# A change to a kernel

A Trainium2 kernel in Tile for eight cores. Each change is traced through the code before it is run; then its result is given, and at the end why.

## The inputs

From the reference program:

~~~python
kernel_name = 'mk_hybrid_d1_jaxref_r8_02353d'
~~~

The reference program's inputs, by name, type and shape, before any split over the cores:

~~~text
L0_attn_a_u: bfloat16 [16, 256, 128]
L0_attn_a_A_log: bfloat16 [64]
L0_attn_a_D: bfloat16 [128]
L0_attn_a_C_re: bfloat16 [128, 64]
L0_attn_a_C_im: bfloat16 [128, 64]
L0_attn_a_log_dt: bfloat16 [128]
L0_attn_b_W_attn: bfloat16 [768, 128]
L0_attn_b_W_proj: bfloat16 [128, 512]
L0_ffn_Wg: bfloat16 [128, 8]
L0_ffn_bg: bfloat16 [8]
L0_ffn_W1: bfloat16 [8, 128, 256]
L0_ffn_b1: bfloat16 [8, 256]
L0_ffn_W2: bfloat16 [8, 256, 128]
L0_ffn_b2: bfloat16 [8, 128]
~~~

## The kernel

This version passes the check below.

~~~python
import math
import ml_dtypes
import numpy as np
import concourse.bass as bass
import concourse.tile as tile
from concourse import mybir
BF = mybir.dt.bfloat16
F32 = mybir.dt.float32
U32 = mybir.dt.uint32
ACT = mybir.ActivationFunctionType
ALU = mybir.AluOpType
AX = mybir.AxisListType
PE = mybir.EngineType.PE
ENG = mybir.EngineType
bf16 = ml_dtypes.bfloat16
def input_shard_spec():
    return {"L0_attn_a_u": (("core_a", "core_b", "hbm"), None, None)}
def _tables():
    k = np.arange(256)[:, None].astype(np.float64)
    l = np.arange(256)[None, :].astype(np.float64)
    ang = (2 * k + 1) * (2 * l + 1) * np.pi / 1024
    sym = np.stack([np.cos(ang), np.sin(ang)], 0)
    cs = sym.transpose(1, 0, 2).reshape(128, 2, 2, 256)
    th = (2 * k + 1) * l * np.pi / 512
    fk = np.stack([np.cos(th), np.sin(th)], 0) / 256.0
    fk = fk.reshape(2, 128, 2, 256).transpose(3, 0, 2, 1)
    fk = fk.reshape(32, 8, 4, 128).transpose(0, 2, 1, 3).reshape(32, 8 * 512)
    fk = np.tile(fk[None], (4, 1, 1)).reshape(128, 8 * 512)
    p = np.arange(128)
    bm = (p[:, None] // 32 == np.arange(4)[None, :]).astype(np.float64)
    io8 = np.broadcast_to(np.arange(8.0)[None], (128, 8))
    hm = ((p[:, None] // 8) % 8 == np.arange(8)[None, :]).astype(np.float64)
    f32 = np.concatenate([bm, io8, hm], 1).astype(np.float32)
    ident = np.eye(128)
    q = np.arange(64)
    triq = (q[None, :] >= (p[:, None] % 64)).astype(np.float64)
    om = np.zeros((128, 4, 32))
    for j in range(4):
        om[:, j, 8 * j:8 * j + 8] = 1
    lo = (p < 64).astype(np.float64)[:, None, None]
    bfc = np.concatenate([ident, triq, om.reshape(128, 128), (om * lo).reshape(128, 128),
                          (om * (1 - lo)).reshape(128, 128)], 1).astype(bf16)
    return cs.reshape(128, 1024).astype(bf16), fk.astype(bf16), f32, bfc
def kernel(tc: tile.TileContext, ins: dict, outs: list) -> None:
    nc = tc.nc
    out = outs[0]
    x_in = ins["L0_attn_a_u"]
    cs_np, fk_np, f32_np, bfc_np = _tables()
    cs_d = nc.inline_tensor(cs_np, name="cs_tab")
    fk_d = nc.inline_tensor(fk_np, name="fk_tab")
    f32_d = nc.inline_tensor(f32_np, name="f32_tab")
    bfc_d = nc.inline_tensor(bfc_np, name="bfc_tab")
    with tc.sbuf_pool(name="const", bufs=1) as cp, tc.sbuf_pool(name="work", bufs=1) as wp:
        alog = cp.tile([128, 1], BF, name="alog")
        for h, q in enumerate((nc.scalar, nc.gpsimd)):
            q.dma_start(alog[64 * h:64 * h + 64, :], ins["L0_attn_a_A_log"][:].unsqueeze(1))
        ldt = cp.tile([128, 128], BF, name="ldt")
        nc.sync.dma_start(ldt[:], ins["L0_attn_a_log_dt"][:].partition_broadcast(128))
        nc.scalar.preload_act_table_set("natural_log_exp_and_others")
        xx = cp.tile([128, 2, 2, 128], BF, name="xx")
        nc.sync.dma_start(xx[:].rearrange("p b c m -> p b (c m)"), x_in.rearrange("b (p c) m -> p b (c m)", c=2))
        x = [xx[:, b] for b in range(2)]
        cdup = cp.tile([128, 2, 64], BF, name="cdup")
        nc.scalar.dma_start(cdup[:], ins["L0_attn_a_C_re"][:, :].unsqueeze(1).to_broadcast([128, 2, 64]))
        bfc = cp.tile([128, 576], BF, name="bfc")
        nc.sync.dma_start(bfc[:], bfc_d[:, :])
        ident = bfc[:, 0:128]
        mz = bfc[:, 128:192]
        om = bfc[:, 192:320].rearrange("p (j c) -> p j c", j=4)
        omz = [bfc[:, 320 + 128 * z:448 + 128 * z].rearrange("p (j c) -> p j c", j=4) for z in range(2)]
        cs = cp.tile([128, 2, 2, 256], BF, name="cs")
        nc.scalar.dma_start(cs[:], cs_d[:, :].rearrange("p (l c k) -> p l c k", l=2, c=2))
        fk = cp.tile([128, 4, 8, 128], BF, name="fk")
        fkv = fk_d[:, :].rearrange("p (c b k) -> p c b k", b=8, c=4)
        nc.sync.dma_start(fk[:, 2:4], fkv[:, 2:4])
        f32c = cp.tile([128, 20], F32, name="f32c")
        nc.scalar.dma_start(f32c[:], f32_d[:, :])
        bm = f32c[:, 0:4]
        io8 = f32c[:, 4:12]
        hm = f32c[:, 12:20]
        nc.sync.dma_start(fk[:, 0:2], fkv[:, 0:2])
        dbc = cp.tile([128, 128], BF, name="dbc")
        nc.sync.dma_start(dbc[:], ins["L0_attn_a_D"][:].partition_broadcast(128))
        wa = cp.tile([128, 6, 128], BF, name="wa")
        nc.sync.dma_start(wa[:], ins["L0_attn_b_W_attn"].rearrange("(s o) c -> o s c", o=128))
        wpr = cp.tile([128, 4, 128], BF, name="wpr")
        nc.sync.dma_start(wpr[:], ins["L0_attn_b_W_proj"].rearrange("c (s k) -> c s k", s=4))
        wgr = cp.tile([128, 8], BF, name="wgr")
        nc.sync.dma_start(wgr[:], ins["L0_ffn_Wg"][:, :])
        wgb = cp.tile([128, 8], BF, name="wgb")
        nc.sync.dma_start(wgb[:], ins["L0_ffn_Wg"][127, :].partition_broadcast(128))
        wg = cp.tile([128, 2, 8], BF, name="wg")
        nc.gpsimd.memset(wg[:, 1, :], 0.0)
        nc.sync.dma_start(wg[127:128, 0, :], ins["L0_ffn_bg"][:].unsqueeze(0))
        w1r = cp.tile([128, 8, 256], BF, name="w1r")
        nc.sync.dma_start(w1r[0:127], ins["L0_ffn_W1"][:, 0:127, :].rearrange("e d h -> d e h"))
        w1l = cp.tile([128, 8, 256], BF, name="w1l")
        nc.sync.dma_start(w1l[:], ins["L0_ffn_W1"][:, 127, :].partition_broadcast(128))
        w1 = cp.tile([128, 8, 256], BF, name="w1")
        nc.sync.dma_start(w1[127:128], ins["L0_ffn_b1"][:, :].unsqueeze(0))
        w2 = cp.tile([128, 16, 128], BF, name="w2")
        nc.sync.dma_start(w2[:], ins["L0_ffn_W2"].rearrange("e (c p) d -> p (e c) d", p=128))
        b2 = cp.tile([8, 128], BF, name="b2")
        nc.sync.dma_start(b2[:], ins["L0_ffn_b2"][:, :])
        jv = wp.tile([128, 40], F32, name="jv")
        nc.gpsimd.iota(jv[:, 0:32], [[-8, 32]], base=0, channel_multiplier=0, allow_small_or_imprecise_dtypes=True)
        nc.gpsimd.iota(jv[:, 32:40], [[-1, 8]], base=0, channel_multiplier=0, allow_small_or_imprecise_dtypes=True)
        eps = wp.tile([128, 1], F32, name="eps")
        nc.vector.memset(eps[:], 1e-5)
        warm = wp.tile([128, 512], BF, name="warm")
        nc.vector.memset(warm[:], 0.0)
        kd = wp.tile([128, 8, 4, 32], BF, name="kd")
        nc.vector.memset(kd[:, :, :, 16:32], 0.0)
        kz = [wp.tile([128, 8, 2, 128], BF, name="kz%d" % b) for b in range(2)]
        vmt = [wp.tile([128, 2, 544], BF, name="vm%d" % b) for b in range(2)]
        vzt = [wp.tile([128, 2, 544], BF, name="vz%d" % b) for b in range(2)]
        vm, vz = ([t_[:, :, 0:512].rearrange("p t (j x) -> p t j x", j=4) for t_ in tt] for tt in (vmt, vzt))
        xnc = {n: wp.tile([128, 2, 128], BF, name=n + "xn") for n in ("m1a", "m1b", "m2a", "m2b")}
        def ln_bn(src, pfx):
            st = wp.tile([128, 2, 6], F32, name=pfx + "st")
            for t in range(2):
                nc.vector.bn_stats(st[:, t, :], src[:, t, :])
            return st
        def ln_aggr(st, pfx):
            mv = wp.tile([128, 2, 2], F32, name=pfx + "mv")
            for t in range(2):
                nc.vector.bn_aggr(mv[:, t, :], st[:, t, :])
            return mv
        def ln_stats(src, pfx):
            return ln_aggr(ln_bn(src, pfx), pfx)
        def ln_rstd(mv, pfx):
            rs = wp.tile([128, 2], F32, name=pfx + "rs")
            nc.scalar.activation(rs[:], mv[:, :, 1], ACT.Ln, bias=eps[:])
            nc.scalar.activation(rs[:], rs[:], ACT.Exp, scale=-0.5)
            return rs
        mhalf = wp.tile([128, 2], F32, name="mhalf")
        nc.vector.memset(mhalf[:], -0.5)
        def pool_rstd(mv, pfx):
            rs = wp.tile([128, 2], F32, name=pfx + "rs")
            nc.gpsimd.tensor_scalar(rs[:], mv[:, :, 1], 1e-5, None, ALU.add)
            nc.gpsimd.tensor_tensor(rs[:], rs[:], mhalf[:], ALU.pow)
            return rs
        def ln_apply(eng, src, dst, mv, rs, m=128):
            for t in range(2):
                eng.tensor_scalar(dst[:, t, 0:m], src[:, t, 0:m], mv[:, t, 0:1], rs[:, t:t + 1],
                                  ALU.subtract, ALU.mult)
        def layernorm(src, dst, pfx, m=128):
            mv = ln_stats(src, pfx)
            ln_apply(nc.vector, src, dst, mv, ln_rstd(mv, pfx), m)
        k1 = wp.tile([128, 4, 128], BF, name="k1")
        x1 = [wp.tile([128, 2, 128], F32, name="x1_%d" % b) for b in range(2)]
        wat = wp.tile([128, 6, 128], BF, name="wat")
        wpt = wp.tile([128, 4, 128], BF, name="wpt")
        with tc.psum_pool(name="ps_k", bufs=1) as pk, tc.manual_schedule(engines={PE, ENG.DVE, ENG.Activation, ENG.Pool}):
            kf = pk.tile([128, 4, 128], F32, name="kf")
            def heat(n):
                for _ in range(n):
                    nc.tensor.matmul(kf[:].rearrange("p a b -> p (a b)"), lhsT=warm[:, 0:128], rhs=warm[:],
                                     start=True, stop=True)
            heat(8)
            nega = wp.tile([128, 1], F32, name="nega")
            dtg = wp.tile([128, 16, 4], F32, name="dtg")
            for h in range(2):
                ps = slice(64 * h, 64 * h + 64)
                nc.scalar.activation(dtg[ps], ldt[ps, :].rearrange("p (mi g) -> p g mi", mi=4)[:, 16 * h:16 * h + 16, :],
                                     ACT.Exp)
            nc.scalar.activation(nega[:], alog[:], ACT.Exp)
            ar1 = wp.tile([128, 64, 32], F32, name="ar1")
            ar2 = wp.tile([128, 64, 8], F32, name="ar2")
            dtf = dtg[:].rearrange("p g m -> p (g m)").unsqueeze(2)
            e1 = wp.tile([128, 16, 128], BF, name="e1")
            e2 = wp.tile([128, 64, 8], BF, name="e2")
            e2c = wp.tile([128, 16, 4, 8], BF, name="e2c")
            u = wp.tile([128, 2, 2, 128], BF, name="u")
            def ar1_part(eng, q):
                s = slice(16 * q, 16 * q + 16)
                eng.tensor_tensor(ar1[:, s, :], dtf[:, s].to_broadcast([128, 16, 32]),
                                  jv[:, 0:32].unsqueeze(1).to_broadcast([128, 16, 32]), ALU.mult)
            def e1_part(q):
                nc.scalar.activation(e1[:].rearrange("p g x -> p (g x)")[:, 512 * q:512 * q + 512],
                                     ar1[:, 16 * q:16 * q + 16, :].rearrange("p s a -> p (s a)"), ACT.Exp, scale=nega[:])
            ar1_part(nc.vector, 0)
            nc.gpsimd.tensor_tensor(ar2[:], dtf.to_broadcast([128, 64, 8]),
                                    jv[:, 32:40].unsqueeze(1).to_broadcast([128, 64, 8]), ALU.mult)
            ar1_part(nc.gpsimd, 2)
            ar1_part(nc.gpsimd, 3)
            e1_part(0)
            ar1_part(nc.vector, 1)
            e1_part(1)
            nc.scalar.activation(e2[:], ar2[:], ACT.Exp, scale=nega[:])
            e1_part(2)
            e1_part(3)
            ct0 = pk.tile([128, 128], BF, name="tpw")
            nc.tensor.transpose(ct0[:], cdup[:].rearrange("p h n -> p (h n)"), ident)
            heat(8)
            cts = wp.tile([128, 16, 4], BF, name="cts")
            for h in range(2):
                ps = slice(64 * h, 64 * h + 64)
                nc.vector.tensor_copy(cts[ps], ct0[ps, :].rearrange("p (mi g) -> p g mi", mi=4)[:, 16 * h:16 * h + 16, :])
            mvs = [ln_stats(x[b], "l%d" % b) for b in range(2)]
            nc.vector.tensor_tensor(e2c[:].rearrange("p g m b -> p (g m) b"), e2[:],
                                    cts[:].rearrange("p g m -> p (g m)").unsqueeze(2).to_broadcast([128, 64, 8]), ALU.mult)
            rss = [pool_rstd(mvs[b], "l%d" % b) for b in range(2)]
            ln_apply(nc.vector, x[0], u[:, 0], mvs[0], rss[0])
            for tl in xnc.values():
                nc.gpsimd.memset(tl[:, :, 127:128], 1.0)
            for b in range(2):
                for tl in (kz[b], vmt[b], vzt[b]):
                    nc.gpsimd.memset(tl[:], 0.0)
            ub = wp.tile([128, 2, 4, 128], BF, name="ub")
            def fwd(b):
                up = pk.tile([128, 4, 128], F32, name="up%d" % b)
                for c in range(4):
                    for lc in range(2):
                        nc.tensor.matmul(up[:, c], lhsT=cs[:, lc, c // 2, (c % 2)::2],
                                         rhs=u[:, b, lc, :], start=(lc == 0), stop=(lc == 1))
                nc.scalar.copy(ub[:, b], up[:])
            for h in range(2):
                ps = slice(64 * h, 64 * h + 64)
                kp = pk.tile([128, 16, 4, 8], F32, name="kp", bufs=2)
                for g in range(16):
                    nc.tensor.matmul(kp[:, g].rearrange("p m b -> p (m b)"), lhsT=e1[ps, g, :],
                                     rhs=e2c[ps, g].rearrange("p m b -> p (m b)"), start=True, stop=True)
                if h == 0:
                    nc.vector.tensor_tensor(kd[:, :, :, 0:16].rearrange("p b m g -> p g m b"), kp[:],
                                            bm.unsqueeze(1).unsqueeze(3).to_broadcast([128, 16, 4, 8]), ALU.mult)
                else:
                    for m in range(4):
                        ps = slice(32 * m, 32 * m + 32)
                        nc.scalar.copy(kd[ps, :, m, 16:32].rearrange("p b g -> p g b"), kp[ps, :, m, :])
            fwd(0)
            ln_apply(nc.vector, x[1], u[:, 1], mvs[1], rss[1])
            wgd = wp.tile([128, 8], F32, name="wgd")
            pa = [wp.tile([128, 4, 128], BF, name="pa%d" % b) for b in range(2)]
            pb = [wp.tile([128, 4, 128], BF, name="pb%d" % b) for b in range(2)]
            yy = [wp.tile([128, 4, 128], BF, name="yy%d" % b) for b in range(2)]
            dbw = wp.tile([128, 128], F32, name="dbw")
            nc.vector.tensor_scalar(dbw[:], dbc[:], 1.0 / 256, None, ALU.mult)
            kfc = [pk.tile([128, 128], F32, name="kp", bufs=2) for _ in range(2)]
            for c in (2, 3, 0, 1):
                dst = kf[:, c, :] if c > 1 else kfc[c][:]
                for b in range(8):
                    nc.tensor.matmul(dst, lhsT=fk[:, c, b, :], rhs=kd[:, b].rearrange("p m g -> p (m g)"),
                                     start=(b == 0), stop=(b == 7))
                if c == 3:
                    nc.scalar.copy(k1[:, 2:4, :], kf[:, 2:4, :])
                    fwd(1)
                    b = 0
                    nc.vector.tensor_tensor(pa[b][:, 2:4], ub[:, b, 2:4], k1[:, 2:4], ALU.mult)
                    nc.vector.tensor_tensor(pb[b][:, 0:2], ub[:, b, 0:2], k1[:, 2:4], ALU.mult)
                if c < 2:
                    nc.vector.tensor_tensor(k1[:, c, :], kfc[c][:], dbw[:], ALU.add)
            wps = pk.tile([128, 4, 128], F32, name="up0")
            wpv = wps[:].rearrange("p a b -> p (a b)").bitcast(BF)
            wps2 = pk.tile([128, 4, 128], BF, name="tpw")
            for s in range(6):
                nc.tensor.transpose(wpv[:, 128 * s:128 * s + 128], wa[:, s, :], ident)
            for s in range(4):
                nc.tensor.transpose(wps2[:, s, :], wpr[:, s, :], ident)
            nc.scalar.copy(wat[:], wpv[:, 0:768].rearrange("p (s c) -> p s c", s=6))
            nc.scalar.copy(wpt[:], wps2[:])
            yps = []
            for b in range(2):
                yp = pk.tile([128, 2, 128], F32, name="yp%d" % b)
                yps.append(yp)
                nc.vector.tensor_tensor(pa[b][:, 0:2], ub[:, b, 0:2], k1[:, 0:2], ALU.mult)
                if b == 0:
                    nc.vector.tensor_tensor(yy[b][:, 0:2], pa[b][:, 0:2], pa[b][:, 2:4], ALU.subtract)
                nc.vector.tensor_tensor(pb[b][:, 2:4], ub[:, b, 2:4], k1[:, 0:2], ALU.mult)
                if b == 0:
                    nc.vector.tensor_tensor(yy[b][:, 2:4], pb[b][:, 0:2], pb[b][:, 2:4], ALU.add)
                if b:
                    nc.vector.tensor_tensor(pa[b][:, 2:4], ub[:, b, 2:4], k1[:, 2:4], ALU.mult)
                    nc.vector.tensor_tensor(x1[0][:], x[0], yps[0][:], ALU.add)
                    mva = ln_stats(x1[0], "m1a")
                    nc.vector.tensor_tensor(pb[b][:, 0:2], ub[:, b, 0:2], k1[:, 2:4], ALU.mult)
                    nc.vector.tensor_tensor(yy[b][:, 0:2], pa[b][:, 0:2], pa[b][:, 2:4], ALU.subtract)
                    nc.vector.tensor_tensor(yy[b][:, 2:4], pb[b][:, 0:2], pb[b][:, 2:4], ALU.add)
                for lc in range(2):
                    for c in range(4):
                        nc.tensor.matmul(yp[:, lc], lhsT=cs[:, c % 2, c // 2, lc::2], rhs=yy[b][:, c],
                                         start=(c == 0), stop=(c == 3))
            for e in range(0, 8, 2):
                nc.gpsimd.tensor_tensor(w1[0:127, e:e + 2], w1r[0:127, e:e + 2], w1l[0:127, e:e + 2], ALU.subtract)
            nc.vector.tensor_tensor(x1[1][:], x[1], yps[1][:], ALU.add)
            nc.vector.tensor_tensor(wgd[0:127], wgr[0:127], wgb[0:127], ALU.subtract)
            nc.vector.tensor_copy(wg[0:127, 0, :], wgd[0:127])
            nc.vector.tensor_tensor(wg[0:127, 1, :], wgd[0:127], wg[0:127, 0, :], ALU.subtract)
        every = [wp.tile([128, 8, 256], BF, name="every%d" % b) for b in range(2)]
        mine = [wp.tile([128, 2, 128], BF, name="mine%d" % b) for b in range(2)]
        x2 = [wp.tile([128, 2, 128], F32, name="x2_%d" % b) for b in range(2)]
        x3 = [wp.tile([128, 2, 128], F32, name="x3_%d" % b) for b in range(2)]
        scale = 1.0 / math.sqrt(8.0)
        with tc.psum_pool(name="ps", bufs=1, reuse_waits="tile") as pp, tc.manual_schedule(engines={PE}):
            def bank(name, shape=(128, 512), dt=F32, tag="a"):
                return pp.tile(list(shape), dt, tag=tag, name=name, bufs=2 if tag == "a" else 1)
            def big(name, shape):
                return pp.tile(list(shape), F32, tag="st", name=name, bufs=2)
            def heat2(n):
                hb = big("heat", (128, 2, 512))
                for i in range(n):
                    nc.tensor.matmul(hb[:, i % 2], lhsT=warm[:, 0:128], rhs=warm[:], start=True, stop=True)
            def ln_transpose(src, pfx, bg, xn=None, mv=None):
                m = 128 if xn is None else 127
                if xn is None:
                    xn = wp.tile([128, 2, 128], BF, name=pfx + "xn")
                mv = mv or ln_stats(src, pfx)
                rs = pool_rstd(mv, pfx) if bg and pfx != "m1b" else ln_rstd(mv, pfx)
                if not bg and pfx != "m1a":
                    heat2(7)
                if bg:
                    yield
                    yield
                ln_apply(nc.vector, src, xn, mv, rs, m)
                if bg:
                    yield
                xt = wp.tile([128, 256], BF, name=pfx + "xt")
                tp = bank(pfx + "tp", (128, 2, 128), BF)
                for t in range(2):
                    nc.tensor.transpose(tp[:, t, :], xn[:, t, :], ident)
                if not bg:
                    heat2(2)
                dst = xt[:].rearrange("p (m t) -> p t m", t=2)
                if bg:
                    nc.vector.tensor_copy(dst, tp[:])
                else:
                    nc.scalar.copy(dst, tp[:])
                yield
                if bg:
                    yield
                return xt
            def moe(xs, xo, pfx, bg):
                xt = yield from ln_transpose(xs, pfx, bg, xnc[pfx], mva if pfx == "m1a" else None)
                hs, ts, ys = {}, {}, {}
                sm = bank(pfx + "sm", (128, 2, 8), tag="a" if bg else "so")
                for t in range(2):
                    for c in range(2):
                        nc.tensor.matmul(sm[:, t, :], lhsT=xt[:, t::2], rhs=wg[:, c, :], start=(c == 0), stop=(c == 1))
                def hidden(g, half=None):
                    if half is None:
                        hp = big(pfx + "hp", (128, 2, 2, 256))
                        h = wp.tile([128, 2, 2, 256], BF, name="h", bufs=4)
                        for i in range(2):
                            for c in range(2):
                                nc.tensor.matmul(hp[:, i, c], lhsT=w1[:, 2 * g + i, c * 128:c * 128 + 128], rhs=xt[:],
                                                 start=True, stop=True)
                        if g == 3:
                            nc.scalar.activation(h[:, 0], hp[:, 0], ACT.Relu)
                            nc.vector.tensor_scalar(h[:, 1], hp[:, 1], 0.0, None, ALU.max)
                        else:
                            nc.scalar.activation(h[:], hp[:], ACT.Relu)
                        hs[g] = h
                        return
                    if half == 0:
                        hs[g] = wp.tile([128, 2, 2, 256], BF, name="h", bufs=4)
                    hp = bank(pfx + "hp", (128, 2, 256))
                    for c in range(2):
                        nc.tensor.matmul(hp[:, c], lhsT=w1[:, 2 * g + half, c * 128:c * 128 + 128], rhs=xt[:],
                                         start=True, stop=True)
                    nc.vector.tensor_scalar(hs[g][:, half], hp[:], 0.0, None, ALU.max)
                def outp(g):
                    y = bank(pfx + "y", (128, 2, 2, 128))
                    h = hs.pop(g)
                    for i in range(2):
                        for t in range(2):
                            for c in range(2):
                                nc.tensor.matmul(y[:, i, t, :], lhsT=h[:, i, c, t::2],
                                                 rhs=w2[:, 4 * g + 2 * i + c, :], start=(c == 0), stop=(c == 1))
                    ys[g] = y
                def scale_y(g):
                    tm = wp.tile([128, 4, 128], BF, name="tm", bufs=6)
                    nc.vector.tensor_tensor(tm[:], ys.pop(g)[:].rearrange("p i t m -> p (i t) m"),
                                            comb[:, 2 * g:2 * g + 2, :].rearrange("p e t -> p (e t)").unsqueeze(2)
                                            .to_broadcast([128, 4, 128]), ALU.mult)
                    ts[g] = tm
                m8 = wp.tile([128, 2, 8], F32, name=pfx + "m8")
                ix = wp.tile([128, 2, 8], U32, name=pfx + "ix")
                for t in range(2):
                    nc.vector.max(m8[:, t, :], sm[:, t, :])
                ed = wp.tile([128, 2], F32, name=pfx + "ed")
                nc.vector.tensor_tensor(ed[:], m8[:, :, 1], m8[:, :, 0], ALU.subtract)
                if not bg:
                    nc.scalar.activation(ed[:], ed[:], ACT.Exp)
                for t in range(2):
                    nc.vector.max_index(ix[:, t, :], m8[:, t, :], sm[:, t, :])
                ixf = wp.tile([128, 2, 2], F32, name=pfx + "ixf")
                nc.vector.tensor_copy(ixf[:], ix[:, :, 0:2])
                oh = wp.tile([128, 2, 2, 8], F32, name=pfx + "oh")
                nc.vector.tensor_tensor(oh[:].rearrange("p t i e -> p (t i) e"),
                                        io8.unsqueeze(1).to_broadcast([128, 4, 8]),
                                        ixf[:].rearrange("p t i -> p (t i)").unsqueeze(2).to_broadcast([128, 4, 8]),
                                        ALU.is_equal)
                if bg:
                    hidden(0, 0)
                    yield
                    hidden(0, 1)
                    yield
                    nc.scalar.activation(ed[:], ed[:], ACT.Exp)
                else:
                    hidden(0)
                    yield
                    hidden(1)
                    yield
                sp = wp.tile([128, 2], F32, name=pfx + "sp")
                nc.vector.tensor_scalar(sp[:], ed[:], 1.0, None, ALU.add)
                w01 = wp.tile([128, 2], F32, name=pfx + "w01")
                nc.vector.reciprocal(w01[:], sp[:])
                tw = wp.tile([128, 2, 8], F32, name=pfx + "tw")
                for t in range(2):
                    nc.vector.scalar_tensor_tensor(tw[:, t], oh[:, t, 1], ed[:, t:t + 1], oh[:, t, 0], ALU.mult, ALU.add)
                comb = wp.tile([128, 8, 2], F32, name=pfx + "comb")
                nc.vector.tensor_tensor(comb[:].rearrange("p e t -> p t e"), tw[:],
                                        w01[:].unsqueeze(2).to_broadcast([128, 2, 8]), ALU.mult)
                cbb = wp.tile([128, 2, 8], BF, name=pfx + "cbb")
                nc.vector.tensor_copy(cbb[:], comb[:].rearrange("p e t -> p t e"))
                def comb_t():
                    ctp = bank(pfx + "ctp", (8, 2, 128), BF, tag="a" if bg else "so")
                    for t in range(2):
                        nc.tensor.transpose(ctp[:, t, :], cbb[:, t, :], ident)
                    cbt = wp.tile([8, 2, 128], BF, name=pfx + "cbt")
                    nc.vector.tensor_copy(cbt[:], ctp[:])
                    return cbt
                def acc_b2():
                    for t in range(2):
                        nc.tensor.matmul(acc[:, t], lhsT=cbt[:, t, :], rhs=b2[:], start=(t == 0), stop=False,
                                         skip_group_check=True)
                def acc_g(g):
                    for i in range(2):
                        nc.tensor.matmul(acc[:].rearrange("p t m -> p (t m)"), lhsT=ident,
                                         rhs=ts[g][:, 2 * i:2 * i + 2].rearrange("p t m -> p (t m)"),
                                         start=False, stop=(g == 3 and i == 1), skip_group_check=True)
                if bg:
                    for g in range(3):
                        hidden(g + 1, 0)
                        yield
                        if g == 1:
                            cbt = comb_t()
                            yield
                        outp(g)
                        scale_y(g)
                        yield
                        hidden(g + 1, 1)
                        yield
                    yield
                    outp(3)
                    scale_y(3)
                    yield
                    yield
                else:
                    hidden(2)
                    outp(0)
                    hidden(3)
                    scale_y(0)
                    yield
                    cbt = comb_t()
                    outp(1)
                    scale_y(1)
                    yield
                    acc = bank(pfx + "acc", (128, 2, 128), tag="vo")
                    acc_b2()
                    acc_g(0)
                    outp(2)
                    scale_y(2)
                    acc_g(1)
                    yield
                    outp(3)
                    scale_y(3)
                    acc_g(2)
                    yield
                    acc_g(3)
                if bg:
                    acc = bank(pfx + "acc", (128, 2, 128))
                    acc_b2()
                    for g in range(4):
                        acc_g(g)
                nc.vector.tensor_tensor(xo[:], xs[:], acc[:], ALU.add)
                yield
            qt = {}
            kt = {}
            ctm = {}
            def prep(b, bg):
                pfx = "at%d" % b
                xt = yield from ln_transpose(x2[b], pfx, bg)
                qt[b] = wp.tile([128, 4, 256], BF, name="qt%d" % b)
                kt[b] = wp.tile([128, 8, 256], BF, name="kt%d" % b)
                kb = wp.tile([128, 256], BF, name="kb%d" % b)
                kp = bank("kps", (128, 256), tag="a" if bg else "vo")
                nc.tensor.matmul(kp[:], lhsT=wat[:, 4, :], rhs=xt[:], start=True, stop=True)
                def q_mm(sp):
                    qp = bank("qps", (128, 2, 256))
                    for s in range(2):
                        nc.tensor.matmul(qp[:, s], lhsT=wat[:, 2 * sp + s, :], rhs=xt[:], start=True, stop=True)
                    return qp
                if bg:
                    nc.vector.tensor_copy(kb[:], kp[:])
                    yield
                    nc.vector.tensor_copy(qt[b][:, 0:2], q_mm(0)[:])
                    for i in (0, 4):
                        nc.vector.tensor_scalar(kt[b][:, i, :], kb[:], hm[:, i:i + 1], None, ALU.mult)
                    yield
                    nc.vector.tensor_copy(qt[b][:, 2:4], q_mm(1)[:])
                    yield
                else:
                    qps = [q_mm(sp) for sp in range(2)]
                    nc.scalar.copy(qt[b][:, 0:2], qps[0][:])
                    for i in (0, 4):
                        nc.vector.tensor_scalar(kt[b][:, i, :], kp[:], hm[:, i:i + 1], None, ALU.mult)
                    nc.scalar.copy(kb[:], kp[:])
                    yield
                    nc.vector.tensor_copy(qt[b][:, 2:4], qps[1][:])
                for i in (1, 5):
                    nc.vector.tensor_scalar(kt[b][:, i, :], kb[:], hm[:, i:i + 1], None, ALU.mult)
                yield
                xz = wp.tile([128, 2, 64], BF, name="xz%d" % b)
                nc.vector.tensor_copy(xz[:], xt[:].rearrange("p (c h m) -> p c h m", c=2, h=2)[:, :, 0, :])
                vp = bank("vps", (128, 3, 128))
                for t in range(2):
                    nc.tensor.matmul(vp[:, t, :], lhsT=xt[:, 128 * t:128 * t + 128], rhs=wat[:, 5, :], start=True, stop=True)
                nc.tensor.matmul(vp[:, 2, :], lhsT=xz[:].rearrange("p c m -> p (c m)"), rhs=wat[:, 5, :], start=True, stop=True)
                def diag(ap):
                    return ap.rearrange("p (j y) -> p j y", j=4)[:, :, 0:128].rearrange(
                        "p j (c e) -> p j c e", c=4)[:, :, :, 0:8]
                def heads(ap):
                    return ap.rearrange("p (c j d) -> p j c d", c=4, j=4)
                for t in range(2):
                    nc.vector.tensor_copy(diag(vmt[b][:, t]), heads(vp[:, t]))
                for z in range(2):
                    ps = slice(64 * z, 64 * z + 64)
                    nc.vector.tensor_copy(diag(vzt[b][ps, z]), heads(vp[ps, 2]))
                for i in (2, 6, 3, 7):
                    nc.vector.tensor_scalar(kt[b][:, i, :], kb[:], hm[:, i:i + 1], None, ALU.mult)
                nc.vector.tensor_copy(kz[b][:, :, 0, 0:64], kt[b][:, :, 0:64])
                nc.vector.tensor_copy(kz[b][:, :, 1, 64:128], kt[b][:, :, 128:192])
                ctm[b] = wp.tile([128, 4, 256], BF, name="ctm%d" % b)
                yield
            oacc = {}
            def scores(b, sp, j, pi):
                q2 = qt[b][:, 2 * sp:2 * sp + 2, :]
                if True:
                    cr = [(ci, slice(64 * ci, 64 * ci + 64), dict(skip_group_check=True, tile_position=(64 * ci, 0)))
                          for ci in range(2)]
                    if j < 4:
                        st = big("st", (128, 2, 2, 256))
                        for ci, r, kw in cr:
                            nc.tensor.matmul(st[:, ci, :, 64:256], lhsT=kt[b][r, 4 * pi + j, 0:128],
                                             rhs=q2[r, :, 64:256], start=True, stop=True, **kw)
                        for ci, r, kw in cr:
                            nc.tensor.matmul(st[:, ci, :, 0:64], lhsT=kt[b][r, 4 * pi + j, 128:256],
                                             rhs=q2[r, :, 192:256], start=True, stop=True, **kw)
                        pt = wp.tile([128, 2, 2, 256], BF, name="pt", bufs=8)
                    else:
                        st = big("stz", (128, 2, 4, 2, 64))
                        for jj in range(4):
                            for z in range(2):
                                for ci, r, kw in cr:
                                    nc.tensor.matmul(st[:, ci, jj], lhsT=kz[b][r, 4 * pi + jj, z, :],
                                                     rhs=q2[r, :, 128 * z:128 * z + 64],
                                                     start=(z == 0), stop=(z == 1), **kw)
                        pt = wp.tile([128, 2, 4, 2, 64], BF, name="pt", bufs=8)
                    sl = "p a b c -> p (a b c)" if j < 4 else "p a b c d -> p (a b c d)"
                    nc.scalar.activation(pt[:].rearrange(sl), st[:].rearrange(sl), ACT.Exp, scale=scale)
                    if j < 4:
                        pm = pt[:, :, :, 0:128].rearrange("p c s (h q) -> p (c s) h q", h=2)
                        nc.gpsimd.affine_select(pm, pm, [[0, 4], [0, 2], [1, 64]], ALU.is_ge, 0.0, base=64,
                                                channel_multiplier=-1)
                    else:
                        pm = pt[:].rearrange("p c j s q -> p (c j s) q")
                        nc.vector.tensor_tensor(pm, pm, mz.unsqueeze(1).to_broadcast([128, 16, 64]), ALU.mult)
                    return pt
            def pvs(b, sp, j, pts):
                first = j == (0, 4)[sp]
                last = j == (4, 3)[sp]
                if first:
                    oacc[b, sp] = (pp.tile([128, 2, 256], F32, name="vo"), pp.tile([128, 2, 256], F32, name="so"))
                vo, so = oacc[b, sp]
                def grp(lv, lo, rhs, osl, start, stop):
                    for dst in (so, vo):
                        for c in range(4):
                            o = slice(32 * c, 32 * c + 32)
                            nc.tensor.matmul(dst[o, :, osl], lhsT=lv[:, o] if dst is vo else lo, rhs=rhs(c), start=start,
                                             stop=stop, skip_group_check=True, tile_position=(0, 32 * c))
                if j < 4:
                    grp(vm[b][:, 0, j], om[:, j, :], lambda c: pts[c % 2][:, c // 2, :, 64:256],
                        slice(64, 256), first, False)
                    grp(vm[b][:, 1, j], om[:, j, :], lambda c: pts[c % 2][:, c // 2, :, 0:64],
                        slice(192, 256), False, last)
                else:
                    for jj in range(4):
                        for z in range(2):
                            grp(vz[b][:, z, jj], omz[z][:, jj, :], lambda c: pts[c % 2][:, c // 2, jj],
                                slice(128 * z, 128 * z + 64), first and jj == 0 and z == 0, last and jj == 3)
                if last:
                    rc = wp.tile([128, 2, 256], F32, name="rc", bufs=2)
                    nc.scalar.activation(rc[:], so[:], ACT.Ln)
                    nc.scalar.activation(rc[:], rc[:], ACT.Exp, scale=-1.0)
                    nc.vector.tensor_tensor(ctm[b][:, 2 * sp:2 * sp + 2, :], vo[:], rc[:], ALU.mult)
            def attention(bs, lag):
                pend = []
                for b in bs:
                    for sp in range(2):
                        for j in ((0, 1, 2, 3, 4), (4, 0, 1, 2, 3))[sp]:
                            p0 = scores(b, sp, j, 0)
                            yield None
                            if len(pend) >= lag:
                                pvs(*pend.pop(0))
                            yield None
                            pend.append((b, sp, j, (p0, scores(b, sp, j, 1))))
                            yield b, sp, j
                while pend:
                    pvs(*pend.pop(0))
            def proj(b):
                op = bank("op", (128, 2, 128))
                for t in range(2):
                    for s in range(4):
                        nc.tensor.matmul(op[:, t, :], lhsT=ctm[b][:, s, t::2], rhs=wpt[:, s, :],
                                         start=(s == 0), stop=(s == 3))
                nc.vector.tensor_tensor(x3[b][:], x2[b][:], op[:], ALU.add)
                yield
            def send(b):
                with tc.collective(replica_groups=[list(range(8))], shared_outs=[every[b][:]], sems=1) as cc:
                    (recv,) = cc.sems
                    cc.remote_dma_broadcast_einops(every[b][:], mine[b][:].rearrange("p t m -> p (t m)"), remote_sem=recv,
                                                   repeat="R p f -> S p R f")
                    cc.wait_inc(recv, 16, acquire=[every[b][:]])
                nc.sync.dma_start(out.rearrange("(r b) (p c) m -> b p r (c m)", b=2, c=2)[b], every[b][:])
                yield
            def chain(*gs):
                for g in gs:
                    yield from g
            def run(g, n=10 ** 9):
                for _ in range(n):
                    try:
                        next(g)
                    except StopIteration:
                        return False
                return True
            def pause(n):
                for _ in range(n):
                    yield
            mA, mB = moe(x1[0], x2[0], "m1a", False), moe(x1[1], x2[1], "m1b", True)
            run(mA, 2)
            run(mB, 1)
            run(mA, 1)
            run(mB, 2)
            run(mA, 1)
            run(mB, 2)
            run(mA)
            pA = prep(0, False)
            run(pA, 2)
            bg1 = chain(pA, pause(2), mB, prep(1, True))
            bg2 = chain(pause(2), proj(0), moe(x3[0], mine[0], "m2a", True), send(0))
            bg = bg1
            for at in attention((0, 1), 2):
                run(bg, 1)
                if at == (0, 1, 3):
                    run(bg1)
                if at == (1, 0, 1):
                    bg = bg2
            run(proj(1))
            mB = moe(x3[1], mine[1], "m2b", False)
            run(bg2)
            run(chain(mB, send(1)))
~~~

## The check

Each version is built for the chip and then run in the instruction-level simulator with its race detector on. The run must end, and the outputs must be finite and agree with the reference within bounds. A version can fail by a data race, a semaphore race, a deadlock, NaN or inf, wrong values, a read of memory that it has not written, or a refusal by the build. The simulator fills memory that was never written with NaN and refuses most reads of bytes that still belong to an earlier tile. Tile gives a tile its slot at its first write; tiles of one tag take their slots in the order in which the code first writes them, while other ready work may be reordered; a deadlock over slots is found when the kernel is built. The race detector takes semaphore waits and drains, with what follows from them, as order. Queue order serves between TensorE's matmuls and transposes, except in the row-tile case below; on another engine it does not order a compute instruction's write after an earlier compute instruction's read, whatever the distance. It also counts as data races, when nothing orders them, two engines on one PSUM bank and 32-partition quadrant, reads included; two matmuls from different row tiles of one tiling mode into one bank and quadrant; and two Pool instructions in which different Q7 cores both read or both write the same 16 partitions, the cores being counted from each operand's start partition. A wait on an engine's compute instruction covers its earlier compute instructions. Most reads of SBUF or PSUM bytes last written under another tensor's name are refused, padding included.

## Change 1, to the kernel above

~~~diff
--- before.py
+++ after.py
@@ -37,9 +37,7 @@
     om = np.zeros((128, 4, 32))
     for j in range(4):
         om[:, j, 8 * j:8 * j + 8] = 1
-    lo = (p < 64).astype(np.float64)[:, None, None]
-    bfc = np.concatenate([ident, triq, om.reshape(128, 128), (om * lo).reshape(128, 128),
-                          (om * (1 - lo)).reshape(128, 128)], 1).astype(bf16)
+    bfc = np.concatenate([ident, triq, om.reshape(128, 128)], 1).astype(bf16)
     return cs.reshape(128, 1024).astype(bf16), fk.astype(bf16), f32, bfc
 def kernel(tc: tile.TileContext, ins: dict, outs: list) -> None:
     nc = tc.nc
@@ -62,12 +60,11 @@
         x = [xx[:, b] for b in range(2)]
         cdup = cp.tile([128, 2, 64], BF, name="cdup")
         nc.scalar.dma_start(cdup[:], ins["L0_attn_a_C_re"][:, :].unsqueeze(1).to_broadcast([128, 2, 64]))
-        bfc = cp.tile([128, 576], BF, name="bfc")
+        bfc = cp.tile([128, 320], BF, name="bfc")
         nc.sync.dma_start(bfc[:], bfc_d[:, :])
         ident = bfc[:, 0:128]
         mz = bfc[:, 128:192]
         om = bfc[:, 192:320].rearrange("p (j c) -> p j c", j=4)
-        omz = [bfc[:, 320 + 128 * z:448 + 128 * z].rearrange("p (j c) -> p j c", j=4) for z in range(2)]
         cs = cp.tile([128, 2, 2, 256], BF, name="cs")
         nc.scalar.dma_start(cs[:], cs_d[:, :].rearrange("p (l c k) -> p l c k", l=2, c=2))
         fk = cp.tile([128, 4, 8, 128], BF, name="fk")
@@ -111,10 +108,10 @@
         nc.vector.memset(warm[:], 0.0)
         kd = wp.tile([128, 8, 4, 32], BF, name="kd")
         nc.vector.memset(kd[:, :, :, 16:32], 0.0)
-        kz = [wp.tile([128, 8, 2, 128], BF, name="kz%d" % b) for b in range(2)]
         vmt = [wp.tile([128, 2, 544], BF, name="vm%d" % b) for b in range(2)]
-        vzt = [wp.tile([128, 2, 544], BF, name="vz%d" % b) for b in range(2)]
-        vm, vz = ([t_[:, :, 0:512].rearrange("p t (j x) -> p t j x", j=4) for t_ in tt] for tt in (vmt, vzt))
+        vzt = [wp.tile([128, 544], BF, name="vz%d" % b) for b in range(2)]
+        vm = [t_[:, :, 0:512].rearrange("p t (j x) -> p t j x", j=4) for t_ in vmt]
+        vz = [t_[:, 0:512].rearrange("p (j x) -> p j x", j=4) for t_ in vzt]
         xnc = {n: wp.tile([128, 2, 128], BF, name=n + "xn") for n in ("m1a", "m1b", "m2a", "m2b")}
         def ln_bn(src, pfx):
             st = wp.tile([128, 2, 6], F32, name=pfx + "st")
@@ -205,7 +202,7 @@
             for tl in xnc.values():
                 nc.gpsimd.memset(tl[:, :, 127:128], 1.0)
             for b in range(2):
-                for tl in (kz[b], vmt[b], vzt[b]):
+                for tl in (vmt[b], vzt[b]):
                     nc.gpsimd.memset(tl[:], 0.0)
             ub = wp.tile([128, 2, 4, 128], BF, name="ub")
             def fwd(b):
@@ -310,7 +307,6 @@
                     heat2(7)
                 if bg:
                     yield
-                    yield
                 ln_apply(nc.vector, src, xn, mv, rs, m)
                 if bg:
                     yield
@@ -326,8 +322,6 @@
                 else:
                     nc.scalar.copy(dst, tp[:])
                 yield
-                if bg:
-                    yield
                 return xt
             def moe(xs, xo, pfx, bg):
                 xt = yield from ln_transpose(xs, pfx, bg, xnc[pfx], mva if pfx == "m1a" else None)
@@ -430,21 +424,18 @@
                                          rhs=ts[g][:, 2 * i:2 * i + 2].rearrange("p t m -> p (t m)"),
                                          start=False, stop=(g == 3 and i == 1), skip_group_check=True)
                 if bg:
+                    yield
                     for g in range(3):
+                        outp(g)
+                        scale_y(g)
                         hidden(g + 1, 0)
                         yield
+                        hidden(g + 1, 1)
                         if g == 1:
                             cbt = comb_t()
-                            yield
-                        outp(g)
-                        scale_y(g)
                         yield
-                        hidden(g + 1, 1)
-                        yield
-                    yield
                     outp(3)
                     scale_y(3)
-                    yield
                     yield
                 else:
                     hidden(2)
@@ -493,7 +484,6 @@
                     return qp
                 if bg:
                     nc.vector.tensor_copy(kb[:], kp[:])
-                    yield
                     nc.vector.tensor_copy(qt[b][:, 0:2], q_mm(0)[:])
                     for i in (0, 4):
                         nc.vector.tensor_scalar(kt[b][:, i, :], kb[:], hm[:, i:i + 1], None, ALU.mult)
@@ -524,13 +514,9 @@
                     return ap.rearrange("p (c j d) -> p j c d", c=4, j=4)
                 for t in range(2):
                     nc.vector.tensor_copy(diag(vmt[b][:, t]), heads(vp[:, t]))
-                for z in range(2):
-                    ps = slice(64 * z, 64 * z + 64)
-                    nc.vector.tensor_copy(diag(vzt[b][ps, z]), heads(vp[ps, 2]))
+                nc.vector.tensor_copy(diag(vzt[b][:]), heads(vp[:, 2]))
                 for i in (2, 6, 3, 7):
                     nc.vector.tensor_scalar(kt[b][:, i, :], kb[:], hm[:, i:i + 1], None, ALU.mult)
-                nc.vector.tensor_copy(kz[b][:, :, 0, 0:64], kt[b][:, :, 0:64])
-                nc.vector.tensor_copy(kz[b][:, :, 1, 64:128], kt[b][:, :, 128:192])
                 ctm[b] = wp.tile([128, 4, 256], BF, name="ctm%d" % b)
                 yield
             oacc = {}
@@ -553,9 +539,10 @@
                         for jj in range(4):
                             for z in range(2):
                                 for ci, r, kw in cr:
-                                    nc.tensor.matmul(st[:, ci, jj], lhsT=kz[b][r, 4 * pi + jj, z, :],
-                                                     rhs=q2[r, :, 128 * z:128 * z + 64],
-                                                     start=(z == 0), stop=(z == 1), **kw)
+                                    nc.tensor.matmul(st[64 * z:64 * z + 64, ci, jj],
+                                                     lhsT=kt[b][r, 4 * pi + jj, 128 * z:128 * z + 64],
+                                                     rhs=q2[r, :, 128 * z:128 * z + 64], start=True, stop=True,
+                                                     skip_group_check=True, tile_position=(64 * ci, 64 * z))
                         pt = wp.tile([128, 2, 4, 2, 64], BF, name="pt", bufs=8)
                     sl = "p a b c -> p (a b c)" if j < 4 else "p a b c d -> p (a b c d)"
                     nc.scalar.activation(pt[:].rearrange(sl), st[:].rearrange(sl), ACT.Exp, scale=scale)
@@ -586,9 +573,17 @@
                         slice(192, 256), False, last)
                 else:
                     for jj in range(4):
-                        for z in range(2):
-                            grp(vz[b][:, z, jj], omz[z][:, jj, :], lambda c: pts[c % 2][:, c // 2, jj],
-                                slice(128 * z, 128 * z + 64), first and jj == 0 and z == 0, last and jj == 3)
+                        for turn in range(2):
+                            for c in range(4):
+                                o = slice(32 * c, 32 * c + 32)
+                                for z in range(2):
+                                    ps = slice(64 * z, 64 * z + 64)
+                                    sums = turn == z
+                                    nc.tensor.matmul((so if sums else vo)[o, :, 128 * z:128 * z + 64],
+                                                     lhsT=om[ps, jj, :] if sums else vz[b][ps, jj, o],
+                                                     rhs=pts[c % 2][ps, c // 2, jj],
+                                                     start=first and jj == 0 and turn == 0, stop=last and jj == 3,
+                                                     skip_group_check=True, tile_position=(64 * z, 32 * c))
                 if last:
                     rc = wp.tile([128, 2, 256], F32, name="rc", bufs=2)
                     nc.scalar.activation(rc[:], so[:], ACT.Ln)
@@ -600,7 +595,6 @@
                     for sp in range(2):
                         for j in ((0, 1, 2, 3, 4), (4, 0, 1, 2, 3))[sp]:
                             p0 = scores(b, sp, j, 0)
-                            yield None
                             if len(pend) >= lag:
                                 pvs(*pend.pop(0))
                             yield None
@@ -647,8 +641,8 @@
             run(mA)
             pA = prep(0, False)
             run(pA, 2)
-            bg1 = chain(pA, pause(2), mB, prep(1, True))
-            bg2 = chain(pause(2), proj(0), moe(x3[0], mine[0], "m2a", True), send(0))
+            bg1 = chain(pA, pause(1), mB, prep(1, True))
+            bg2 = chain(pause(1), proj(0), moe(x3[0], mine[0], "m2a", True), send(0))
             bg = bg1
             for at in attention((0, 1), 2):
                 run(bg, 1)
~~~

### Trace

1. The hunks in order.
- `_tables`: `bfc` loses the two masked `om` blocks, leaving 320 columns.
- Tile `bfc` becomes `[128, 320]` and `omz` goes.
- The Pool memset loop drops `kz`.
- `ln_transpose`, bg branch: two yields removed.
- `moe`, bg branch: one yield added, others removed, `outp`/`scale_y` moved before `hidden(g + 1, 0)`, `comb_t` moved.
- `prep`: one yield removed; the `vzt` copy covers all partitions; the `kz` copies go.
- `scores`, j == 4: four 64x64 tile positions into `stz`.
- `pvs`, j == 4: K=64 row tiles with 32-column tiles into `so` and `vo`.
- `attention`: one yield removed. Both `pause(2)` become `pause(1)`.

2. Constants. 128 + 64 + 128 = 320 columns, and `om = bfc[:, 192:320]` ends at 320. The DMA from `bfc_d` has the same shape. No remaining line names `omz` or `kz`.

3. `vz` bytes. `diag` splits 544 into 4 groups of 136 and takes c stride 32, e in 0:8, so an element sits at 136j + 32c + e. In the view `(j x)` of 0:512 that is block j, column 8j + 32c + e, which matches `om`, where block j has ones at 8j..8j+7. The last element is 408 + 96 + 7 = 511. The memset writes all 544 columns first. `heads(vp[:, 2])` is `[128, 4, 4, 8]`, the same as `diag`. The rows of `vp[:, 2]` come from `xz`: c = 0 gives partitions 0:64, c = 1 gives 64:128. Slicing with `ps` therefore selects the same values that the old padded copy held. Closed.

4. Are the new score values the old ones? Old: z=0 used `kz[..., 0, 0:64]`, a copy of `kt[..., 0:64]`, which filled partitions 0:64; z=1 filled 64:128 from `kt[..., 128:192]`. New: `lhsT=kt[b][r, 4 * pi + jj, 128 * z:128 * z + 64]` gives the same columns, and the output `st[64 * z:64 * z + 64, ci, jj]` is `[64, 2, 64]`, as is the moving operand. Every cell of `stz` is written: 2 ci, 4 jj, both halves. The Exp reads only written cells.

5. Do the score tiles collide? `stz` holds 2·4·2·64·4 = 4096 bytes per partition, and one ci step is 2048 bytes, a full bank. Row tile 64·ci therefore always writes bank ci. Within a bank, z=0 covers quadrants 0-1 and z=1 covers quadrants 2-3, both from the same row tile. Different row tiles never meet in a bank. Each `start=True` clears bits only, and no group here accumulates. Column starts 0 and 64 match the output partitions, row starts match the operands. Closed by the ci index.

6. `pvs`, j == 4. `vo` and `so` are `[128, 2, 256]` F32, 2048 bytes, one bank each. First trip, jj=0, turn=0, c=0:
- z=0: `sums` true, writes `so[0:32, :, 0:64]` from row tile 0, position (0, 0).
- z=1: `sums` false, writes `vo[0:32, :, 128:192]` from row tile 64, position (64, 0).
So the two neighbours hit different banks. c=1, 2, 3 repeat this on quadrants 1 to 3.
Turn=1, c=0:
- z=0: writes `vo[0:32, :, 0:64]` from row tile 0.
- z=1: writes `so[0:32, :, 128:192]` from row tile 64.

7. What orders turn 0's write of `so` quadrant 0 by row tile 0 before turn 1's write of `so` quadrant 0 by row tile 64? Both are in the same 64-row, 32-column mode. The columns are disjoint (0:64 against 128:192 in each half), but the conflict is per bank and quadrant. The Trainium skill's PSUM page says that different row tiles may not access the same bank at once, that software must synchronise them, and that the fault is raised at 4 or more fp32 columns. Each matmul here writes 128 columns. The printed code puts no semaphore, drain or non-PE instruction between them, and Tile gives two TensorE instructions queue order only. Seven instructions separate the two writes; they sit on other tiles of the same mode, except that (0, 0) does not itself block (64, 0). Could the chain through tile (64, 0) serve? It orders the turn-0 `vo` write before the turn-1 `so` write, both on row tile 64, and says nothing of row tile 0's write to `so`. The TensorE page gives program-order start and completion, but tiles overlap in flight, and the check does not accept queue order across row tiles.

8. A middle trip: jj=1, turn=0, c=0, z=0 writes `so[0:32]` from row tile 0 again, after jj=0, turn=1, c=0, z=1 wrote it from row tile 64; `vo` mirrors this. The last trip, jj=3, turn=1, c=3 has the same pair on quadrant 3. So the pattern repeats for both b and sp. The `turn` loop only spaces the accesses. The removed form used K=128 through `grp`, with all 128 rows in one row tile, which had no such pair.

9. Values and bits in `pvs`. For sp=1 first, start at jj=0, turn=0 clears `so` by z=0 and `vo` by z=1. In turn 1, the other columns find clear bits and overwrite, then accumulate. For sp=0, j=4 is last, with start false everywhere. Arithmetic would be right if timing allowed.

10. Yields. The background `mB` now reaches `hidden(0, 1)` by its fifth step, where it takes the fifth `h` tile. `mA` had emitted `outp(0)` before that, so the slot is released by earlier code. `outp(g)` reads `hs[g]`, filled in full before it: `hs[0]` ahead of the loop, the others by the previous trip. Each tag "a" bank is drained by the lines after it. `cbt` comes at g == 1, before `acc_b2`. No wait points forward.

11. Does `proj(0)` still follow the last `ctm[0]` write? Index 9 is (0, 1, 3); with lag 2 it is popped at index 11, which is (1, 0, 1), exactly when `bg = bg2`. `run(bg1)` at (0, 1, 3) completes `prep(1)` before `scores(1, ...)`. Closed.

12. Weighing: shapes, initialisation, values and slots hold up. The fault is the row-tile pair on `so` and `vo`, met on the first j == 4 `pvs` and on every schedule, since PE order is fixed by hand and no wait lies between. The forecast is a data race reported between two matmuls.

Verdict before the run: it fails with a data race (chance of passing: 13 in 100).

### Result

The version failed with a data race.

~~~text
concourse.bass_interp.WorkerRaceCondition: Worker process crashed during simulation: 1 (exit code 1), 2 (exit code 1), 3 (exit code 1), 4 (exit code 1), 5 (exit code 1), 6 (exit code 1), 7 (exit code 1), 8 (exit code 1)
Worker 1 raised bass_rust.PsumBankConflict: PSUM bank conflict (core 0): PE WRITE(vo_711) and the earlier PE WRITE(vo_711) both use PSUM bank 7, partitions 0-31, and nothing orders them: the earlier instruction is PE instruction #884 and engine PE is only synchronized with PE instructions through #820. PSUM collision: two Tensor Engine matmuls from different row tiles (stationary operands at SBUF partitions 64 and 0, tiling mode 64x32) write the same PSUM bank quadrant (partitions 0-31 and 0-31) without ordering. The PE array runs different row tiles of one tiling mode concurrently; on trn2 th [cut]
Prior Instruction I-978 :  PE Matmult out=[dt.float32@vo_711_set+128:[[512, 32], [256, 2], [1, 64]]] in=[dt.bfloat16@pt_831_set+65536:[[1024, 64], [1, 128]], dt.bfloat16@vz0_153_set+34816:[[544, 64], [1, 32]]] start_tensor_calc=False stop_tensor_calc=False tile_size=(64, 32) tile_position=(64, 0) ldweights=False  layer=timed_kernel
Current Instruction I-985 :  PE Matmult out=[dt.float32@vo_711_set:[[512, 32], [256, 2], [1, 64]]] in=[dt.bfloat16@pt_831_set:[[1024, 64], [1, 128]], dt.bfloat16@vz0_153_set:[[544, 64], [1, 32]]] start_tensor_calc=False stop_tensor_calc=False tile_size=(64, 32) tile_position=(0, 0) ldweights=False  layer=timed_kernel
Prior Instruction Traceback:
File "kernel.py", line 647, in kernel
for at in attention((0, 1), 2):
File "kernel.py", line 599, in attention
pvs(*pend.pop(0))
File "kernel.py", line 582, in pvs
nc.tensor.matmul((so if sums else vo)[o, :, 128 * z:128 * z + 64],
Current Instruction Tra
~~~

## Trying a fix

Step 7 found this fault. The message names its mirror on `vo_711`: I-978, tile (64, 0), is turn 0, c=0, z=1; I-985, tile (0, 0), is turn 1, c=0, z=0. Both write bank 7, partitions 0-31. Giving each z its own bank removes every such pair.

~~~diff
--- before.py
+++ after.py
@@ -559,35 +559,40 @@
                 last = j == (4, 3)[sp]
                 if first:
-                    oacc[b, sp] = (pp.tile([128, 2, 256], F32, name="vo"), pp.tile([128, 2, 256], F32, name="so"))
-                vo, so = oacc[b, sp]
-                def grp(lv, lo, rhs, osl, start, stop):
-                    for dst in (so, vo):
+                    oacc[b, sp] = (pp.tile([128, 2, 2, 128], F32, name="vo"), pp.tile([128, 2, 2, 128], F32, name="so"))
+                halves = oacc[b, sp]
+                def grp(hq, lv, lo, rhs, osl, start, stop):
+                    for w in range(2):
                         for c in range(4):
                             o = slice(32 * c, 32 * c + 32)
-                            nc.tensor.matmul(dst[o, :, osl], lhsT=lv[:, o] if dst is vo else lo, rhs=rhs(c), start=start,
+                            nc.tensor.matmul(halves[hq][o, w, :, osl], lhsT=lo if w else lv[:, o], rhs=rhs(c),
+                                             start=start and w == 0,
                                              stop=stop, skip_group_check=True, tile_position=(0, 32 * c))
                 if j < 4:
-                    grp(vm[b][:, 0, j], om[:, j, :], lambda c: pts[c % 2][:, c // 2, :, 64:256],
-                        slice(64, 256), first, False)
-                    grp(vm[b][:, 1, j], om[:, j, :], lambda c: pts[c % 2][:, c // 2, :, 0:64],
-                        slice(192, 256), False, last)
+                    grp(0, vm[b][:, 0, j], om[:, j, :], lambda c: pts[c % 2][:, c // 2, :, 64:128],
+                        slice(64, 128), first, False)
+                    grp(1, vm[b][:, 0, j], om[:, j, :], lambda c: pts[c % 2][:, c // 2, :, 128:256],
+                        slice(0, 128), first, False)
+                    grp(1, vm[b][:, 1, j], om[:, j, :], lambda c: pts[c % 2][:, c // 2, :, 0:64],
+                        slice(64, 128), False, last)
                 else:
                     for jj in range(4):
-                        for turn in range(2):
+                        for w in range(2):
                             for c in range(4):
                                 o = slice(32 * c, 32 * c + 32)
                                 for z in range(2):
                                     ps = slice(64 * z, 64 * z + 64)
-                                    sums = turn == z
-                                    nc.tensor.matmul((so if sums else vo)[o, :, 128 * z:128 * z + 64],
-                                                     lhsT=om[ps, jj, :] if sums else vz[b][ps, jj, o],
+                                    nc.tensor.matmul(halves[z][o, w, :, 0:64],
+                                                     lhsT=om[ps, jj, :] if w else vz[b][ps, jj, o],
                                                      rhs=pts[c % 2][ps, c // 2, jj],
-                                                     start=first and jj == 0 and turn == 0, stop=last and jj == 3,
+                                                     start=first and jj == 0 and w == 0, stop=last and jj == 3,
                                                      skip_group_check=True, tile_position=(64 * z, 32 * c))
                 if last:
                     rc = wp.tile([128, 2, 256], F32, name="rc", bufs=2)
-                    nc.scalar.activation(rc[:], so[:], ACT.Ln)
+                    for hq in range(2):
+                        nc.scalar.activation(rc[:, :, 128 * hq:128 * hq + 128], halves[hq][:, 1], ACT.Ln)
                     nc.scalar.activation(rc[:], rc[:], ACT.Exp, scale=-1.0)
-                    nc.vector.tensor_tensor(ctm[b][:, 2 * sp:2 * sp + 2, :], vo[:], rc[:], ALU.mult)
+                    for hq in range(2):
+                        qs = slice(128 * hq, 128 * hq + 128)
+                        nc.vector.tensor_tensor(ctm[b][:, 2 * sp:2 * sp + 2, qs], halves[hq][:, 0], rc[:, :, qs], ALU.mult)
             def attention(bs, lag):
                 pend = []
~~~

Row tile z now writes only `halves[z]`, one bank of values and sums for 128 queries; the full-row writes are split at query 128. Each tile stays at 2048 bytes. Values and sums share a bank, so only the `w == 0` matmul clears bits, once per bank and quadrant; the sums then overwrite. The main risks are that flag bookkeeping and a later fault hidden so far, perhaps in the shortened yields. Chance of passing: 85 in 100.

The patched version passed the check.

The run confirms that giving each z its own bank clears the check, clearing flags and shortened yields included; the patched version was not run on a chip. The patch cures the fault and keeps the row tiles without added waits. It gives up the wide split: a j < 4 `pvs` now issues 24 matmuls instead of 16, and the Ln and the final multiply come in two halves. `stz` needs no mending.

## Why change 1 failed

The rule that decides the case is on the Trainium skill's PSUM page: different row tiles of one mode may not write one bank and quadrant unordered. The page measured error 1004 at 4 or more fp32 columns per matmul; each matmul here writes 128, so the same error can arise on a chip wherever the two overlap. This version itself was not run on one. Before the change, the matmuls into `so` and `vo` were full-height, which left a single row tile on those banks.

The trace in hindsight. The forecast was right, and by the right cause. Steps 6 and 7 decided it.

Step 7 is false in a count: "Seven instructions separate the two writes". For the `so` pair, turn 0, c = 0, z = 0 is the first matmul and turn 1, c = 0, z = 1 the tenth, so eight lie between. Its next clause, "they sit on other tiles of the same mode", is false as well: the second matmul sits on (64, 0) and the ninth on (0, 0), the pair's own tiles.

Step 10 is false on `hidden(0, 1)`, "where it takes the fifth `h` tile". The tile is taken in `hidden(0, 0)`, in `mB`'s fourth step; its release by `outp(0)` still holds.

The pair reported is the `vo` one, which step 6 had listed and step 7 examined only through `so`. The patched version keeps the shortened yields and passed, which agrees with steps 10 and 11 that slots and the order before `proj(0)` hold.

To carry over. When a full-height matmul is split into row tiles, list for each PSUM bank and quadrant which row tiles write it; alternating banks by turn still lets both tiles meet there, disjoint columns or not, unless the bank is chosen by row tile or a wait or an explicit drain lies between.
